# A change to a kernel

A Trainium2 kernel in raw Bass. Each change is traced through the code before it is run; then its result is given, and at the end why.

## The inputs

From the reference program:

~~~python
kernel_name = 'mk_hybrid_d1_jaxref_r8_3d8558'
~~~

The reference program's inputs, by name, type and shape:

~~~text
L0_attn_a_x: float32 [2, 2048, 128]
L0_attn_a_wq: float32 [1, 128, 128]
L0_attn_a_wk: float32 [1, 128, 128]
L0_attn_a_wv: float32 [1, 128, 128]
L0_attn_a_wo: float32 [1, 128, 128]
L0_attn_b_Wq: float32 [128, 1024]
L0_attn_b_Wk: float32 [128, 1024]
L0_attn_b_Wv: float32 [128, 1024]
L0_attn_b_Wf: float32 [128, 1024]
L0_attn_b_Wb: float32 [128, 16]
L0_attn_b_A_log: float32 [16]
L0_attn_b_dt_bias: float32 [1024]
L0_attn_b_Wg: float32 [128, 1024]
L0_attn_b_bg: float32 [1024]
L0_attn_b_Wo: float32 [1024, 128]
L0_attn_b_norm_w: float32 [64]
L0_ffn_W_r: float32 [128, 128]
L0_ffn_W_k: float32 [128, 128]
L0_ffn_W_v: float32 [128, 128]
L0_ffn_mu_r: float32 [128]
L0_ffn_mu_k: float32 [128]
~~~

## The kernel

This version passes the check below. Parts that the changes do not touch are left out, as marked.

~~~python
from contextlib import ExitStack
import numpy as np
import concourse.bass as bass
from concourse import mybir
F32 = mybir.dt.float32
F32R = mybir.dt.float32r
ALU = mybir.AluOpType
ACT = mybir.ActivationFunctionType
AX = mybir.AxisListType
P = 128
B, T, C = 2, 2048, 128
NT = T // P
GT = 4
G = GT * P
NG = T // G
# ... lines 16 to 29 left out
def qkv_phase(nc, io, X, const, qk_hi, qk_lo, V):
    ctx = ExitStack()
    with ctx:
        sb = lambda name, shape, dt=F32: ctx.enter_context(nc.sbuf_tensor("qkv_" + name, shape, dt))
        sem = lambda name: ctx.enter_context(nc.semaphore("qkv_" + name))
# ... lines 35 to 71 left out
        def _(eng):
            eng.dma_start(const[:, :], io["const"]).then_inc(loaded_const, 16)
            for i in range(NG):
# ... lines 75 to 84 left out
        def _(eng):
# ... lines 86 to 106 left out
            with eng.Fori(0, NG - 1) as i:
# ... lines 108 to 113 left out
            rstds(2 * NG - 1, 1)
            for b in range(B):
                for r in range(2):
                    rotated(NG - 1, b, r)
        @block.vector
        def _(eng):
# ... lines 120 to 158 left out
            with eng.Fori(1, NG - 1) as i:
                group(i, 0, (i, 1))
                group(i, 1, (i + 1, 0))
            group(NG - 1, 0, (NG - 1, 1))
            group(NG - 1, 1, None)
        @block.scalar
        def _(eng):
            eng.wait_ge(loaded_w, 16)
            eng.activation(w_hi[:, :, :], w[:, 0:4, :], ACT.Copy).then_inc(w_hi_ready, 1)
            def copy_x(g, b):
                eng.wait_ge(xt_full, g + 1)
                eng.activation(xT[:, b, :], xt_ps[:, :], ACT.Copy).then_inc(xt_copied, 1)
                eng.activation(x_hi[:, b, :], xt_ps[:, :], ACT.Copy).then_inc(xt_copied, 1)
            def high_part(i, b, r):
                eng.wait_ge(rot_ready[r], 2 * i + b + 1)
                at = (r * B + b) * T + i * G
                eng.activation(qk_hi[:, bass.ds(at, G)], rot[:, r, :], ACT.Copy).then_inc(rot_hi[r], 1)
            def group(i, b, nxt):
                g = 2 * i + b
                eng.wait_ge(v_full, g + 1)
                eng.activation(V[:, bass.ds(tile_of(i, b, 0), GT), :], v_ps[:, :].rearrange("p (t c) -> p t c", t=GT),
                               ACT.Copy).then_inc(v_read, 1)
# ... lines 181 to 185 left out
            with eng.Fori(0, NG - 1) as i:
                group(i, 0, (2 * i + 1, 1))
                group(i, 1, (2 * i + 2, 0))
            group(NG - 1, 0, (2 * NG - 1, 1))
            group(NG - 1, 1, None)
        @block.tensor
        def _(eng):
            eng.wait_ge(loaded_const, 16)
            def turn_x(g, b, first=False):
                if not first:
                    eng.wait_ge(xt_copied, 2 * g)
                for j in range(GT):
                    eng.wait_ge(xn_ready, GT * g + j + 1)
                    mm = eng.transpose(xt_ps[:, j * P:(j + 1) * P], xn[:, b, j * P:(j + 1) * P], ident)
                mm.then_inc(xt_full, 1)
            def values(g, b, first=False):
                eng.wait_ge(xt_copied, 2 * g + 2)
                if not first:
                    eng.wait_ge(v_read, g)
                for j in range(GT):
                    mm = eng.matmul(v_ps[:, j * P:(j + 1) * P], xT[:, b, j * P:(j + 1) * P], w[:, 4, :], start=True, stop=True)
                mm.then_inc(v_full, 1)
            def project(g, b, r, first=False):
                eng.wait_ge(xlo_ready, g + 1)
                for k in (2 * r, 2 * r + 1):
                    if not first:
                        eng.wait_ge(pr_read[k], g)
                    eng.matmul(pr_ps[k][:, :], w_hi[:, k, :], x_hi[:, b, :], start=True, stop=False)
                    eng.matmul(pr_ps[k][:, :], w_lo[:, k, :], x_hi[:, b, :], start=False, stop=False)
                    eng.matmul(pr_ps[k][:, :], w_hi[:, k, :], x_lo[:, b, :], start=False, stop=True).then_inc(pr_full[k], 1)
            def group(g, b, nxt, first=False):
                values(g, b, first)
                project(g, b, 0, first)
                if nxt:
                    turn_x(*nxt)
                project(g, b, 1, first)
            turn_x(0, 0, first=True)
            eng.wait_ge(w_hi_ready, 1)
            eng.wait_ge(weights_split, 1)
            group(0, 0, (1, 1), first=True)
            group(1, 1, (2, 0))
            with eng.Fori(1, NG - 1) as i:
                group(2 * i, 0, (2 * i + 1, 1))
                group(2 * i + 1, 1, (2 * i + 2, 0))
            group(2 * NG - 2, 0, (2 * NG - 1, 1))
            group(2 * NG - 1, 1, None)
def attention_phase(nc, io, X, const, qk_hi, qk_lo, V, w5_hi, w5_lo):
    ctx = ExitStack()
    with ctx:
        sb = lambda name, shape, dt=F32: ctx.enter_context(nc.sbuf_tensor("at_" + name, shape, dt))
        sem = lambda name: ctx.enter_context(nc.semaphore("at_" + name))
        ident = const[:, C_IDENT:C_IDENT + P]
        causal = const[:, C_NEG:C_NEG + P]
        wo = sb("wo", [P, P])
        w5_raw = sb("w5_raw", [P, 2, HD])
        q_hi = sb("q_hi", [P, 2, P], F32R)
        q_lo = sb("q_lo", [P, 2, P], F32R)
        top = sb("top", [P, 2, GT])
        ntop = sb("ntop", [P, 2, 2])
        probs = sb("probs", [P, 2, T])
        probsT = sb("probsT", [P, 2, G])
        psums = sb("psums", [P, 2, GT])
        total = sb("total", [P, 2, 2])
        o_n = sb("o_n", [P, 2, P])
        oT = sb("oT", [P, 2, P])
        s_ps = ctx.enter_context(nc.psum_tensor("at_s_ps", [P, T], F32))
        t_ps = [ctx.enter_context(nc.psum_tensor(f"at_t_ps{k}", [P, G], F32)) for k in range(2)]
        o_ps = [ctx.enter_context(nc.psum_tensor(f"at_o_ps{k}", [P, G], F32)) for k in range(2)]
        wo_loaded = sem("wo_loaded")
        w5_loaded = bank_sems(sem, "w5_loaded", 2)
        w5_hi_done, w5_lo_done = sem("w5_hi_done"), sem("w5_lo_done")
        q_here = sem("q_here")
        s_full = bank_sems(sem, "s_full", NG)
        masked, top_ready, ntop_step = sem("masked"), sem("top_ready"), sem("ntop_step")
        exp_ready = sem("exp_ready")
        t_full = bank_sems(sem, "t_full", 2)
        t_read = bank_sems(sem, "t_read", 2)
        pv_used = sem("pv_used")
        o_full, total_step, o_ready = sem("o_full"), sem("total_step"), sem("o_ready")
        x_ready = sem("x_ready")
# ... lines 266 to 271 stand in the diff
        jobs = []
        for n in range(NT + 2):
            if n < NT:
                jobs += [("probs", n, j) for j in range(blocks(n))]
            if 1 <= n <= NT:
                jobs.append(("oT", n - 1, 0))
            if n >= 2:
                jobs.append(("wo", n - 2, 0))
        NJ = len(jobs)
        assert NJ % 2 == 0
        JOB = {job: k for k, job in enumerate(jobs)}
# ... lines 283 to 288 stand in the diff
            for k in range(5):
                if k >= 2:
                    eng.wait_ge(w5_lo_done, k - 1)
                eng.dma_start(w5_raw[:, k % 2, :], io["w5"][:, k * HD:(k + 1) * HD]).then_inc(w5_loaded[k % 2], 16)
        @block.gpsimd
# ... lines 294 to 303 stand in the diff
            def split_w5(k):
                eng.wait_ge(w5_loaded[k % 2], 16 * (k // 2 + 1))
                part = slice(k * HD, (k + 1) * HD)
                eng.tensor_copy(w5_hi[:, part], w5_raw[:, k % 2, :]).then_inc(w5_hi_done, 1)
                eng.wait_ge(w5_hi_done, k + 1)
                eng.tensor_tensor(w5_lo[:, part], w5_raw[:, k % 2, :], w5_hi[:, part].bitcast(F32),
                                  ALU.subtract).then_inc(w5_lo_done, 1)
            with eng.Fori(0, B) as b:
                for n in range(NT):
                    bring_q(b, n)
            for k in range(5):
                split_w5(k)
        @block.tensor
        def _(eng):
            eng.wait_ge(wo_loaded, 16)
            eng.sem_inc(o_full, CREDIT)
            for j in range(NG):
                eng.sem_inc(s_full[j], CREDIT)
# ... lines 322 to 328 stand in the diff
                    at = (B + b) * T + j * G
                    out = s_ps[:, j * G:j * G + width]
                    k_hi, k_lo = qk_hi[:, bass.ds(at, width)], qk_lo[:, bass.ds(at, width)]
                    eng.matmul(out, q_hi[:, n % 2, :], k_hi, start=True, stop=False)
                    eng.matmul(out, q_lo[:, n % 2, :], k_hi, start=False, stop=False)
                    eng.matmul(out, q_hi[:, n % 2, :], k_lo, start=False, stop=True).then_inc(s_full[j], 1)
            def wait_bank(b, job):
                k, before = ring(b, job)
                eng.wait_ge(t_read[k], before + CREDIT)
                return t_ps[k], t_full[k]
            def transposes(b, n, j):
                N = b * NT + n
                eng.wait_ge(exp_ready, b * BLK[NT] + BLK[n] + j + 1 + CREDIT)
                bank, full = wait_bank(b, ("probs", n, j))
                for t in range(min(GT, n + 1 - j * GT)):
                    mm = eng.transpose(bank[:, t * P:(t + 1) * P], probs[:, n % 2, (j * GT + t) * P:(j * GT + t + 1) * P], ident)
                mm.then_inc(full, 1)
            def values(b, n, j):
                N = b * NT + n
                k, before = ring(b, ("probs", n, j))
                eng.wait_ge(t_read[k], before + 1 + CREDIT)
                if j == 0:
                    if n >= 2:
                        eng.wait_ge(o_ready, N - 1 + CREDIT)
                    else:
                        eng.wait_ge(o_ready, b * NT + CREDIT)
                for t in range(min(GT, n + 1 - j * GT)):
                    kt = j * GT + t
                    mm = eng.matmul(o_ps[n % 2][:, 0:P], probsT[:, (BLK[n] + j) % 2, t * P:(t + 1) * P],
                                    V[:, bass.ds(b * NT + kt, 1), :], start=(kt == 0), stop=(kt == n))
                    if kt == n:
                        mm.then_inc(o_full, 1)
                    elif t == GT - 1:
                        mm.then_inc(pv_used, 1)
            def turn_o(b, n):
                eng.wait_ge(o_ready, b * NT + n + 1 + CREDIT)
                bank, full = wait_bank(b, ("oT", n, 0))
                eng.transpose(bank[:, 0:P], o_n[:, n % 2, :], ident).then_inc(full, 1)
            def project_o(b, n):
                k, before = ring(b, ("oT", n, 0))
                eng.wait_ge(t_read[k], before + 1 + CREDIT)
                bank, full = wait_bank(b, ("wo", n, 0))
                eng.matmul(bank[:, 0:P], oT[:, n % 2, :], wo[:, :], start=True, stop=True).then_inc(full, 1)
            with eng.Fori(0, B) as b:
                scores(b, 0)
                for n in range(NT + 2):
                    last = blocks(n) if n < NT else 0
                    for j in range(min(last, 2)):
                        transposes(b, n, j)
                    if n + 1 < NT:
                        scores(b, n + 1)
                    for j in range(last):
                        values(b, n, j)
                        if j + 2 < last:
                            transposes(b, n, j + 2)
                    if 1 <= n <= NT:
                        turn_o(b, n - 1)
                    if n >= 2:
                        project_o(b, n - 2)
        @block.vector
        def _(eng):
# ... lines 390 to 396 stand in the diff
                        eng.tensor_tensor(diag, diag, causal, ALU.add).then_inc(masked, 1)
                        eng.wait_ge(masked, N + 1)
                    end = min((j + 1) * G, (n + 1) * P)
                    eng.tensor_reduce(top[:, n % 2, j:j + 1], s_ps[:, j * G:end], AX.X, ALU.max).then_inc(top_ready, 1)
                eng.wait_ge(top_ready, b * BLK[NT] + BLK[n + 1])
# ... lines 402 to 421 stand in the diff
                eng.tensor_reduce(total[:, n % 2, 0:1], psums[:, n % 2, 0:blocks(n)], AX.X, ALU.add).then_inc(total_step, 1)
                eng.wait_ge(total_step, 2 * N + 1)
                eng.reciprocal(total[:, n % 2, 1:2], total[:, n % 2, 0:1]).then_inc(total_step, 1)
            def copy_oT(b, n):
                k, before = ring(b, ("oT", n, 0))
                eng.wait_ge(t_full[k], before + 1)
                eng.tensor_copy(oT[:, n % 2, :], t_ps[k][:, 0:P]).then_inc(t_read[k], 1)
            def residual(b, n):
                k, before = ring(b, ("wo", n, 0))
# ... lines 431 to 452 stand in the diff
                        residual(b, n - 2)
        @block.scalar
        def _(eng):
            def exponentials(b, n):
                N = b * NT + n
                eng.wait_ge(ntop_step, 2 * N + 2)
                if n >= 2:
                    k, before = ring(b, ("probs", n - 2, blocks(n - 2) - 1))
                    eng.wait_ge(t_full[k], before + 1)
                else:
                    eng.wait_ge(o_full, b * NT + CREDIT)
                for j in range(blocks(n)):
                    end = min((j + 1) * G, (n + 1) * P)
                    eng.activation(probs[:, n % 2, j * G:end], s_ps[:, j * G:end], ACT.Exp, bias=ntop[:, n % 2, 1:2],
                                   scale=1.0 / C, accum_out=psums[:, n % 2, j:j + 1]).then_inc(exp_ready, 1)
            def scale_o(b, n):
                N = b * NT + n
                eng.wait_ge(o_full, N + 1 + CREDIT)
                eng.wait_ge(total_step, 2 * N + 2)
                eng.activation(o_n[:, n % 2, :], o_ps[n % 2][:, 0:P], ACT.Copy, scale=total[:, n % 2, 1:2]).then_inc(o_ready, 1)
            eng.sem_inc(exp_ready, CREDIT)
            eng.sem_inc(o_ready, CREDIT)
# ... lines 475 to 480 stand in the diff
class Tile:
    def __init__(self, i, off):
        self.i, self.off = i, off
        self.m = 2 * i + off
        self.b = off % 2
        self.n = i + off // 2
        self.x = (off % 2) * NT + i + off // 2
    def later(self, k):
        return Tile(self.i, self.off + k)
    def count(self, per_tile, k=0):
        return 2 * per_tile * self.i + per_tile * self.off + k
def ffn_weights(nc, io, sb, sem):
    w = sb("fw_w", [P, 3, P])
    mu = sb("fw_mu", [P, 2])
    rest = sb("fw_rest", [P, 2])
    wr = sb("fw_wr", [P, 2, P])
    wk = sb("fw_wk", [P, 2, P])
    wk_hi = sb("fw_wk_hi", [P, 2, P], F32R)
    wk_lo = sb("fw_wk_lo", [P, 2, P], F32R)
    wv = sb("fw_wv", [P, P])
    loaded, rest_ready, scaled, wk_hi_ready, wk_lo_ready = (
        sem("fw_" + n) for n in ("loaded", "rest_ready", "scaled", "wk_hi_ready", "wk_lo_ready"))
    with nc.Block() as block:
        @block.sync
        def _(eng):
            eng.dma_start(w[:, :, :], io["w_ffn"]).then_inc(loaded, 16)
            eng.dma_start(mu[:, :], io["mu"]).then_inc(loaded, 16)
        @block.vector
        def _(eng):
            eng.wait_ge(loaded, 32)
            eng.tensor_scalar(rest[:, :], mu[:, :], -1.0, 1.0, ALU.mult, ALU.add).then_inc(rest_ready, 1)
            eng.tensor_scalar(wk[:, 0, :], w[:, 1, :], mu[:, 1:2], None, ALU.mult).then_inc(scaled, 1)
            eng.wait_ge(rest_ready, 1)
            eng.tensor_scalar(wk[:, 1, :], w[:, 1, :], rest[:, 1:2], None, ALU.mult).then_inc(scaled, 1)
            eng.tensor_scalar(wr[:, 0, :], w[:, 0, :], mu[:, 0:1], None, ALU.mult).then_inc(scaled, 1)
            eng.tensor_scalar(wr[:, 1, :], w[:, 0, :], rest[:, 0:1], None, ALU.mult).then_inc(scaled, 1)
            eng.tensor_scalar(wv[:, :], w[:, 2, :], 0.5, None, ALU.mult).then_inc(scaled, 1)
        @block.scalar
        def _(eng):
            eng.wait_ge(scaled, 2)
            eng.activation(wk_hi[:, :, :], wk[:, :, :], ACT.Copy).then_inc(wk_hi_ready, 1)
        @block.gpsimd
        def _(eng):
            eng.wait_ge(wk_hi_ready, 1)
            eng.tensor_tensor(wk_lo[:, :, :], wk[:, :, :], wk_hi[:, :, :].bitcast(F32), ALU.subtract).then_inc(wk_lo_ready, 1)
    return wr, wk_hi, wk_lo, wv
def ffn_phase(nc, X, const, weights, name, out=None):
    wr, wk_hi, wk_lo, wv = weights
    ctx = ExitStack()
    with ctx:
        sb = lambda what, shape, dt=F32: ctx.enter_context(nc.sbuf_tensor(name + what, shape, dt))
        sem = lambda what: ctx.enter_context(nc.semaphore(name + what))
        psum = lambda what: ctx.enter_context(nc.psum_tensor(name + what, [P, G], F32))
        ident = const[:, C_IDENT:C_IDENT + P]
        mhalf = sb("mhalf", [P, GT])
        eps = sb("eps", [P, GT])
        held = sb("held", [P, 1])
        stats = sb("stats", [P, 2, GT, 6])
        mv = sb("mv", [P, 2, GT, 2])
        rstd = sb("rstd", [P, 2, GT])
        xn = sb("xn", [P, 2, G])
        xT = sb("xT", [P, 2, 1 + G])
        x_hi = sb("x_hi", [P, 2, 1 + G], F32R)
        x_lo = sb("x_lo", [P, 2, 1 + G], F32R)
        k_pos = sb("k_pos", [P, 2, G])
        k_act = sb("k_act", [P, 2, G])
        r_tanh = sb("r_tanh", [P, 2, G])
        gated = sb("gated", [P, 2, G])
        xt_ps = [psum(f"xt_ps{b}") for b in range(2)]
        k_ps = [psum(f"k_ps{b}") for b in range(2)]
        r_ps = [psum(f"r_ps{b}") for b in range(2)]
        o_ps = [psum(f"o_ps{b}") for b in range(2)]
        (set_up, stats_ready, moments_ready, rstd_step, xn_ready, xt_full, carried, xt_ready, hi_ready, lo_ready, k_full,
         k_pos_ready, k_act_ready, r_full, r_ready, o_full, gated_ready, x_ready, stored) = (sem(n) for n in (
             "set_up", "stats_ready", "moments_ready", "rstd_step", "xn_ready", "xt_full", "carried", "xt_ready", "hi_ready",
             "lo_ready", "k_full", "k_pos_ready", "k_act_ready", "r_full", "r_ready", "o_full", "gated_ready", "x_ready", "stored"))
        GROUPS = B * NG
        def run_slots(eng, slot):
            whole = (GROUPS - 1 - 2) // 2
            for k in range(2):
# ... lines 561 to 605 left out
        def _(eng):
# ... lines 607 to 623 left out
            def output(g):
                eng.wait_ge(r_ready, g.count(1, AHEAD + 1))
                eng.wait_ge(o_full, g.count(1, AHEAD + 1))
# ... lines 627 to 639 left out
        def _(eng):
# ... lines 641 to 643 left out
            def copy_x(g):
                eng.wait_ge(xt_full, g.count(1, 1))
                if late(g):
                    eng.wait_ge(k_full, g.count(1, -1))
                    eng.wait_ge(r_full, g.count(1, -1))
                    eng.activation(xT[:, g.b, 0:1], xT[:, g.b, G:G + 1], ACT.Copy).then_inc(carried, 1)
                    eng.wait_ge(carried, g.count(1, -1))
                eng.activation(xT[:, g.b, 1:1 + G], xt_ps[g.b][:, :], ACT.Copy).then_inc(xt_ready, 1)
                eng.wait_ge(xt_ready, g.count(1, 1))
                eng.activation(x_hi[:, g.b, :], xT[:, g.b, :], ACT.Copy).then_inc(hi_ready, 1)
# ... lines 654 to 657 left out
            def square(g):
# ... lines 659 to 661 left out
                eng.wait_ge(o_full, g.count(1, AHEAD - 1))
# ... lines 663 to 671 left out
        def _(eng):
            eng.sem_inc(o_full, AHEAD)
# ... lines 674 to 697 left out
            def values(g):
# ... lines 699 to 702 left out
                mm.then_inc(o_full, 1)
# ... lines 704 to 717 left out
def linear_phase(nc, io, X, const, w5_hi, w5_lo):
    ctx = ExitStack()
    with ctx:
        sb = lambda what, shape, dt=F32: ctx.enter_context(nc.sbuf_tensor("la_" + what, shape, dt))
        sem = lambda what: ctx.enter_context(nc.semaphore("la_" + what))
        psum = lambda what: ctx.enter_context(nc.psum_tensor("la_" + what, [P, G], F32))
# ... lines 724 to 772 left out
        t_ps = [psum(f"t_ps{r}") for r in range(2)]
# ... lines 774 to 777 left out
        names = ("rate_step rate_ready set_up decay_exp decay_ready w_out_ready stats_ready moments_ready rstd_step xn_ready x_turned "
                 "xt_ready xlo_ready beta_full beta_ready fb_ready gb_ready f_ready g_ready "
                 "qsq_ready ksq_ready usq_ready qsq_summed ksq_summed ssq_ready ssk_ready ssu_ready coef_step vb_ready kd_ready faded_ready qd_ready "
                 "o_full u_ready state_full state_ready ug_ready scale_step og_ready y_full x_ready").split()
        s = {n: sem(n) for n in names}
        pr_full, pr_read = bank_sems(sem, "pr_full", 2), bank_sems(sem, "pr_read", 2)
        t_full, t_read = bank_sems(sem, "t_full", 2), bank_sems(sem, "t_read", 2)
# ... lines 785 to 791 left out
        def projected(eng, tl, kind, half):
            bank, before = proj(tl, (kind, half))
            eng.wait_ge(pr_read[bank], before + 1)
# ... lines 795 to 845 left out
        def run_steps(eng, step):
# ... lines 847 to 851 left out
            for m in range(2 * loops + 1, LAST + 1):
                step(Tile(0, m), ahead=m + 2 <= LAST, last=m == LAST)
        block = ctx.enter_context(nc.Block())
        @block.tensor
        def _(eng):
# ... lines 857 to 865 left out
            def project(tl, job):
                bank, before = proj(tl, job)
# ... lines 868 to 870 left out
                eng.wait_ge(pr_read[bank], before)
# ... lines 872 to 882 left out
            def turning(tl, job):
                bank, before = turn(tl, job)
                eng.wait_ge(t_read[bank], before)
                return t_ps[bank], t_full[bank]
            def turned(tl, job):
                bank, before = turn(tl, job)
                eng.wait_ge(t_read[bank], before + 1)
# ... lines 890 to 915 left out
            def attend(tl, first):
# ... lines 917 to 919 left out
                for half in range(2):
# ... lines 921 to 932 left out
                    mm.then_inc(s["o_full"], 1)
# ... lines 934 to 949 left out
            def step(tl, first=False, ahead=True, last=False):
                nxt, prv = tl.later(1), tl.later(-1)
                own = [lambda j=j: turn_qk(tl, j) for j in (("qT", 0), ("kT", 0), ("qT", 1), ("kT", 1))]
                own += [lambda: scores(tl, 0), lambda: turn_x(tl.later(2)) if ahead else None, lambda: scores(tl, 1),
                        lambda: None if last else betas(nxt, ahead)]
                for n_, job in enumerate(PROJ):
                    if not last:
# ... lines 957 to 976 left out
        def _(eng):
# ... lines 978 to 986 left out
            def add_bias(tl, job):
                bank, before = proj(tl, job)
                eng.wait_ge(pr_full[bank], before + 1)
# ... lines 990 to 998 left out
            def decayed(tl, n_):
                bank, before = turn(tl, ("qk", n_))
                eng.wait_ge(t_full[bank], before + 1)
                if n_ == 0:
                    eng.wait_ge(s["o_full"], tl.count(2))
                heads = slice(8 * (n_ // 2) + n_ % 2, 8 * (n_ // 2) + 8, 2)
                eng.tensor_tensor(pT[:, heads, :], t_ps[bank][:, :].rearrange("p (h t) -> p h t", h=4),
                                  decay[:, heads, :], ALU.mult).then_inc(t_read[bank], 1)
            def gate_o(tl):
                for half in range(2):
                    part = slice(half * G, (half + 1) * G)
                    eng.wait_ge(s["o_full"], tl.count(2, half + 1))
# ... lines 1011 to 1034 left out
            def step(tl, first=False, ahead=True, last=False):
# ... lines 1036 to 1040 left out
                if not last:
# ... lines 1042 to 1044 left out
                if not last:
# ... lines 1046 to 1053 left out
                if not last:
# ... lines 1055 to 1059 left out
                if not last:
                    guard(nxt, ssq[:, nxt.b, :], "qsq_summed", 256 * RMS_EPS, "ssq_ready")
                decayed(tl, 3)
                if not last:
# ... lines 1064 to 1086 left out
        def _(eng):
            def copy_x(tl):
                eng.wait_ge(s["x_turned"], tl.count(1, 1))
                eng.activation(xT[:, tl.b, :], m_ps[:, 0:P], ACT.Copy).then_inc(s["xt_ready"], 1)
                eng.activation(x_hi[:, tl.b, :], m_ps[:, 0:P], ACT.Copy).then_inc(s["xt_ready"], 1)
            def silu(tl, job):
                bank, before = proj(tl, job)
                kind, half = job
                eng.wait_ge(pr_full[bank], before + 1)
# ... lines 1096 to 1100 left out
            def copy_turned(tl, job, where):
                bank, before = turn(tl, job)
                half = job[1]
                eng.wait_ge(t_full[bank], before + 1)
                eng.activation(where[:, 4 * half:4 * half + 4, :], t_ps[bank][:, :].rearrange("p (r t) -> p r t", r=4),
                               ACT.Copy).then_inc(t_read[bank], 1)
# ... lines 1107 to 1122 left out
            def step(tl, first=False, ahead=True, last=False):
                nxt, prv = tl.later(1), tl.later(-1)
                if not last:
# ... lines 1126 to 1130 left out
                if not last:
# ... lines 1132 to 1134 left out
                if not last:
# ... lines 1136 to 1140 left out
                if not last:
# ... lines 1142 to 1167 left out
        def _(eng):
# ... lines 1169 to 1197 left out
            def decay_queries(tl):
                bank, before = turn(tl, ("qT", 1))
                eng.wait_ge(t_read[bank], before + 1)
# ... lines 1201 to 1210 left out
            def step(tl, first=False, ahead=True, last=False):
# ... lines 1212 to 1221 left out
                if not last:
# ... lines 1223 to 1296 left out
~~~

## The check

Each version is built for the chip and then run in the instruction-level simulator with its race detector on. The run must end, and the outputs must be finite and agree with the reference within bounds. A version can fail by a data race, a semaphore race, a deadlock, NaN or inf, wrong values, a read of memory that it has not written, or a refusal by the build. The simulator fills memory that was never written with NaN and refuses most reads of bytes that still belong to an earlier tile.

## Change 1, to the kernel above

~~~diff
--- before.py
+++ after.py
@@ -266,6 +266,8 @@
         block = ctx.enter_context(nc.Block())
         def blocks(n):
             return n // GT + 1
+        def scored(n):
+            return [n // GT] + list(range(n // GT))
         BLK = [sum(blocks(m) for m in range(n)) for n in range(NT + 1)]
         BANK = [[sum(1 for m in range(n) if blocks(m) > k) for n in range(NT + 1)] for k in range(NG)]
         CREDIT = 1
@@ -283,6 +285,22 @@
         def ring(b, job):
             k = JOB[job]
             return k % 2, b * (NJ // 2) + k // 2
+        JOBS_OF = [(n, j) for n in range(NT) for j in range(blocks(n))]
+        INNER = [sum(blocks(m) - 1 for m in range(n)) for n in range(NT + 1)]
+        def copy_probs(eng, copy, b, n, j):
+            k, before = ring(b, ("probs", n, j))
+            eng.wait_ge(t_full[k], before + 1)
+            width = min(G, (n + 1) * P - j * G)
+            m = BLK[n] + j
+            if m >= 2:
+                pn, pj = JOBS_OF[m - 2]
+                if pj == blocks(pn) - 1:
+                    eng.wait_ge(o_full, b * NT + pn + 1 + CREDIT)
+                else:
+                    eng.wait_ge(pv_used, b * INNER[NT] + INNER[pn] + pj + 1)
+            else:
+                eng.wait_ge(o_full, b * NT + CREDIT)
+            copy(probsT[:, m % 2, 0:width], t_ps[k][:, 0:width]).then_inc(t_read[k], 1)
         @block.sync
         def _(eng):
             eng.dma_start(wo[:, :], io["wo"]).then_inc(wo_loaded, 16)
@@ -294,10 +312,11 @@
         def _(eng):
             def bring_q(b, n):
                 if n >= 2:
-                    j = blocks(n - 2) - 1
+                    j = scored(n - 2)[-1]
                     eng.wait_ge(s_full[j], b * BANK[j][NT] + BANK[j][n - 2] + 1 + CREDIT)
                 else:
-                    eng.wait_ge(s_full[NG - 1], b * BANK[NG - 1][NT] + CREDIT)
+                    j = scored(NT - 1)[-1]
+                    eng.wait_ge(s_full[j], b * BANK[j][NT] + CREDIT)
                 at = b * T + n * P
                 eng.tensor_copy(q_hi[:, n % 2, :], qk_hi[:, bass.ds(at, P)]).then_inc(q_here, 1)
                 eng.tensor_copy(q_lo[:, n % 2, :], qk_lo[:, bass.ds(at, P)]).then_inc(q_here, 1)
@@ -322,7 +341,7 @@
             def scores(b, n):
                 N = b * NT + n
                 eng.wait_ge(q_here, 2 * N + 2)
-                for j in range(blocks(n)):
+                for j in scored(n):
                     used = BLK[n - 1] + j + 1 if n >= 1 and j < blocks(n - 1) else 0
                     eng.wait_ge(exp_ready, b * BLK[NT] + used + CREDIT)
                     width = G if j < n // GT else max(2 * P, (n % GT + 1) * P)
@@ -390,7 +409,7 @@
             def maxima(b, n):
                 N = b * NT + n
                 last = n // GT
-                for j in range(blocks(n)):
+                for j in scored(n):
                     eng.wait_ge(s_full[j], b * BANK[j][NT] + BANK[j][n] + 1 + CREDIT)
                     if j == last:
                         diag = s_ps[:, n * P:(n + 1) * P]
@@ -402,20 +421,6 @@
                 eng.tensor_reduce(ntop[:, n % 2, 0:1], top[:, n % 2, 0:blocks(n)], AX.X, ALU.max, negate=True).then_inc(ntop_step, 1)
                 eng.wait_ge(ntop_step, 2 * N + 1)
                 eng.tensor_scalar(ntop[:, n % 2, 1:2], ntop[:, n % 2, 0:1], 1.0 / C, None, ALU.mult).then_inc(ntop_step, 1)
-            def copy_probs(b, n, j):
-                k, before = ring(b, ("probs", n, j))
-                eng.wait_ge(t_full[k], before + 1)
-                width = min(G, (n + 1) * P - j * G)
-                m = BLK[n] + j
-                if m >= 2:
-                    pn, pj = JOBS_OF[m - 2]
-                    if pj == blocks(pn) - 1:
-                        eng.wait_ge(o_full, b * NT + pn + 1 + CREDIT)
-                    else:
-                        eng.wait_ge(pv_used, b * INNER[NT] + INNER[pn] + pj + 1)
-                else:
-                    eng.wait_ge(o_full, b * NT + CREDIT)
-                eng.tensor_copy(probsT[:, m % 2, 0:width], t_ps[k][:, 0:width]).then_inc(t_read[k], 1)
             def sum_rows(b, n):
                 N = b * NT + n
                 eng.wait_ge(exp_ready, b * BLK[NT] + BLK[n + 1] + CREDIT)
@@ -431,22 +436,18 @@
                 eng.wait_ge(t_full[k], before + 1)
                 xt = X[:, bass.ds(b * NT + n, 1), :]
                 eng.tensor_tensor(xt, t_ps[k][:, 0:P].rearrange("p (t c) -> p t c", t=1), xt, ALU.add).then_inc(t_read[k], 1)
-            JOBS_OF = [(n, j) for n in range(NT) for j in range(blocks(n))]
-            INNER = [sum(blocks(m) - 1 for m in range(n)) for n in range(NT + 1)]
             for k in range(2):
                 eng.sem_inc(t_read[k], CREDIT)
             with eng.Fori(0, B) as b:
                 maxima(b, 0)
                 for n in range(NT + 2):
                     last = blocks(n) if n < NT else 0
-                    for j in range(min(last, 2)):
-                        copy_probs(b, n, j)
                     if n + 1 < NT:
                         maxima(b, n + 1)
                     if n < NT:
                         sum_rows(b, n)
                     for j in range(2, last):
-                        copy_probs(b, n, j)
+                        copy_probs(eng, eng.tensor_copy, b, n, j)
                     if 1 <= n <= NT:
                         copy_oT(b, n - 1)
                     if n >= 2:
@@ -475,6 +476,8 @@
             with eng.Fori(0, B) as b:
                 exponentials(b, 0)
                 for n in range(NT):
+                    for j in range(min(blocks(n), 2)):
+                        copy_probs(eng, lambda o, i: eng.activation(o, i, ACT.Copy), b, n, j)
                     if n + 1 < NT:
                         exponentials(b, n + 1)
                     scale_o(b, n)
~~~

### Trace

1. Hunks in order.
 - `scored(n)`: new block order, last block first.
 - `JOBS_OF`, `INNER` and `copy_probs(eng, copy, ...)` move up to phase scope. The helper touches `t_ps`, `t_full`, `t_read`, `probsT`, `o_full`, `pv_used`.
 - `bring_q`: its waits on `s_full[j]` pick the new last block.
 - `scores` (TensorE) and `maxima` (VectorE) iterate `scored(n)` over the four banks of `s_ps`.
 - VectorE loses its own `copy_probs`, and its calls for j = 0, 1; it keeps j = 2, 3.
 - ScalarE gains the copies for j = 0, 1, before `exponentials(b, n + 1)`.

2. Names and operands. `copy_probs` uses `ring`, `BLK`, `blocks`, `INNER` and `JOBS_OF`, all bound at phase scope before any engine body. The lambda passes `eng.activation(o, i, ACT.Copy)`, the form already used in `scale_o` without its scale. Input is fp32 PSUM, output fp32 SBUF, and ScalarE may read PSUM. Width is at most 512, one bank. Legal. Nothing new is allocated.

3. `scored`: n=0 gives [0]; n=4 gives [1,0]; n=15 gives [3,0,1,2]. Each block still appears once, so each `s_full[j]` has the same count, and `BANK[j][n]` still holds the earlier uses.

4. Does `bring_q` still wait for the final reader of a q slot? For n=6, `scored(4)[-1]` = 0; the wait is on `s_full[0]` at b*16 + 4 + 1 + 1, which is the increment of `scores(4)` in bank 0, its last group. For n<2 in b=1, `scored(15)[-1]` = 2 and the wait is BANK[2][16] + 1 = 9, reached by the last group of `scores(15)`. Slot 0 was last read by `scores(14)`, earlier on TensorE, and the Trainium skill's TensorE page says matmuls complete in program order. At b=0 the value 1 comes from `eng.sem_inc(s_full[j], CREDIT)`. Counts agree.

5. Can `scores(n)` overwrite scores not yet read by the exponentials? For n=5, j=1 comes first: `used` = BLK[4]+1+1 = 6, so exp(4) must be wholly done; then j=0 needs 5, already met. For n=4, j=1 is not in n-1, so `used` = 0: in b=0 bank 1 is unused; in b=1 the wait is 40 + 1, which covers every exponential of batch 0. Bank 1 is distinct from bank 0, which exp(3) reads, so no two engines share a bank. The write is guarded.

6. `maxima` follows the same order. It waits on `s_full[j]` for each block, masks the diagonal at `j == last`, and waits `masked` at N + 1 before reducing. `top` columns are indexed by j, and the closing `top_ready` wait demands all blocks. The order is immaterial to the result.

7. `t_read[k]` now has increments from two engines. Can a wait be met by the wrong one? Each fill of bank k begins with `eng.wait_ge(t_read[k], before + CREDIT)`, and each reader waits `t_full[k]` at before + 1. So use u+1's increment follows a fill that followed use u's increment. First trip: `probs(0,0)` is job 0, bank 0; the fill waits for 1, VectorE's credit; ScalarE's copy follows the fill and makes 2. Job 1 is `probs(1,0)` in bank 1, likewise behind its own credit. Job 2, `oT` 0, waits for 2 in bank 0, then VectorE makes 3. The chain is single file, so no unordered increment exists.

8. `probsT` slots. m=0, 1 wait `o_full` at b*16 + 1: in b=1 all values of batch 0 have finished. BLK[16] = 40 is even, so parity carries over. n=8, j=0: m = BLK[8] = 12, m-2 = (7,0), not last, so `pv_used` at INNER[7]+0+1 = 4: n=4..6 gave three, (7,0) gives the fourth. j=1: m-2 = (7,1), `o_full` at b*16 + 8 + 1. j=2 on VectorE: m-2 = (8,0), INNER[8]+1 = 5. Reader side: `values` waits `t_read[k]` at before + 1 + CREDIT, met only by that job's copy, whichever engine made it. Both directions hold.

9. VectorE lost the waits of the early copies before `maxima(n + 1)`. What leaned on them?
 - `ntop[(n+1)%2]`, read by exp(n-1): `sum_rows(n-1)` in the previous trip waits `exp_ready` at BLK[n] + CREDIT.
 - `total[n%2]`, read by `scale_o(n-2)`: `copy_oT(n-2)` in trip n-1 waits for the transpose of `o_n`, which waited `o_ready` from that scale.
 - `psums`: exp(n+1) waits for `maxima(n+1)`, after `sum_rows(n-1)`, whose `total_step` wait follows the reduce.
 - `oT`: `residual(n-2)` in trip n precedes `copy_oT(n)`.
 None needed the removed waits.

10. ScalarE's neighbours. exp(n+1) rewrites `probs[(n+1)%2]`; its wait on `t_full` of the last block of n-1 is unchanged. `scale_o(n)` writes `o_n[n%2]` after `o_full` for n, and `turn_o(n-2)` was issued on TensorE before `values(n)`, in completion order. No gap opens.

11. Is there a cycle? Trip n=0: exp(0), transpose, ScalarE copy needs only `o_full` ≥ 1; TensorE issues `scores(1)` needing exp(0); VectorE's `maxima(1)` follows; `values(0,0)` has its copy; `scale_o(0)` has `sum_rows(0)`. Trip n=8: TensorE's `transposes(8,0)` and `(8,1)` need `copy_oT(6)` and `residual(5)`, both in VectorE's trip 7. ScalarE copies (8,0) and (8,1) need `values(7,*)`, issued earlier. `scores(9)` needs exp(8), done in ScalarE's trip 7. VectorE's `maxima(9)` needs only that. `values(8,0)` then frees slot 0, `transposes(8,2)` needs ScalarE's copy of (8,0), and VectorE copies (8,2) after `sum_rows(8)`. ScalarE's exp(9) waits only for `maxima(9)` and the transposes of n=7. No loop. Trip 15 omits exp(16) and `scores(16)`; trips 16 and 17 have only `oT` and `wo` jobs, on VectorE as before. Job 71 closes the batch; NJ/2 = 36 per bank, and batch 1 starts at that count.

12. Banks read at once: ScalarE in `t_ps[k]` against VectorE in the other `t_ps` or in `s_ps`; an individual `t_ps` bank has one owner at a time by step 7.

13. Weighing: no fault was found. The riskiest new access is ScalarE's read of `t_ps` and write of `probsT` beside VectorE's; `eng.wait_ge(t_full[k], before + 1)` and the `o_full`/`pv_used` waits in `copy_probs`, with `wait_bank` on TensorE, close it. The forecast is that the check will be passed.

Verdict before the run: it passes the check (chance of passing: 92 in 100).

### Result

The version passed the check.

## Why change 1 passed

A near version failed with a data race:

~~~text
RaceCondition: Single-core race (core 0)
WRITE(at_q_hi) without proper synchronization with prior op READ(at_q_hi) which is PE instruction #197, but this WRITE is only synchronized with PE instructions through #194.
Prior Instruction I-1255 :  PE Matmult out=[dt.float32@at_s_ps_set:[[2048, 128], [1, 512]]] in=[dt.float32r@qk_lo_set:R[PE_tmp_1122][[8192, 128], [1, 512]], dt.float32r@at_q_hi_set:[[256, 128], [1, 128]]] start_tensor_calc=False stop_tensor_calc=True tile_size=(128, 128) tile_position=(0, 0)  update:S[at_s_full0]++1
[cut]
~~~

From that version to this one:

~~~diff
--- before.py
+++ after.py
@@ -313,8 +313,9 @@
             def bring_q(b, n):
                 if n >= 2:
-                    j = blocks(n - 2) - 1
+                    j = scored(n - 2)[-1]
                     eng.wait_ge(s_full[j], b * BANK[j][NT] + BANK[j][n - 2] + 1 + CREDIT)
                 else:
-                    eng.wait_ge(s_full[NG - 1], b * BANK[NG - 1][NT] + CREDIT)
+                    j = scored(NT - 1)[-1]
+                    eng.wait_ge(s_full[j], b * BANK[j][NT] + CREDIT)
                 at = b * T + n * P
                 eng.tensor_copy(q_hi[:, n % 2, :], qk_hi[:, bass.ds(at, P)]).then_inc(q_here, 1)
~~~

The riskiest point is the Pool copy in `bring_q` that overwrites a `q_hi`/`q_lo` slot that TensorE reads, and may start only when the last of those reads is done. `scores` now runs `scored(n)`, so the diagonal block goes first: for n = 4 the order is [1, 0]. The slot is free only after the last group issued, which is bank 0. The line `j = scored(n - 2)[-1]` picks that bank, so the wait is on `s_full[0]` at `b * 16 + 4 + 1 + 1`. By the Trainium skill's TensorE page, matmuls complete in program order, so this covers every group of that query tile.

The near version kept `blocks(n - 2) - 1`, which under the new order names the first group issued. Its run reported that the write of `at_q_hi` is synchronized "only ... through #194" while #197, the reader, updates `at_s_full0`. The three matmuls of one group fit between those two numbers. The pair is likely the copy for n = 6 against bank 0 of tile 4, the first tile with two blocks.

The rule comes from the code and the message: wait on the last-issued reader, or on a matmul issued after it. The `else` branch changes likewise, to `scored(NT - 1)[-1]` = 2; its old form was not run alone. In the passing kernel blocks ran in ascending order, so `blocks(n - 2) - 1` was the last group there.

The trace in hindsight. Step 4 decided it: it recomputed which bank is issued last and checked 4 + 1 + 1 and the batch value 8 + 1 = 9 for bank 2, and both recount. One statement is false: step 11 says the first ScalarE copy "needs only `o_full` ≥ 1", but `copy_probs` first waits `t_full[k]` at `before + 1` as well. The transpose listed just before it supplies that count, so the no-cycle finding stands. The other counts recount: 40 blocks, `INNER[7]` = 3, 72 jobs, 36 per bank. The pass settles for the simulator the doubts about two engines incrementing `t_read` and about the removed early copies on VectorE. It settles nothing about the chip.

To carry over. When the issue order of a set of reading matmuls changes, recheck each wait that stands for "the last read is done", and confirm that it names the group now issued last, including at the loop's wrap to the next batch.
